# A change to a kernel

A Trainium2 kernel in raw Bass. Each change is traced through the code before it is run; then its result is given, and at the end why.

## The kernel

This version passes the check below. Parts that the changes do not touch are left out, as marked.

~~~python
from contextlib import ExitStack
import concourse.bass as bass
from concourse import mybir
F32 = mybir.dt.float32
F32R = mybir.dt.float32r
ALU = mybir.AluOpType
ACT = mybir.ActivationFunctionType
AX = mybir.AxisListType.X
P = 128
D = 256
KT = D // P
G = 4
W4 = G * P
H = 8
HD = D // H
HA = HD + 1
FF = 4 * D
FT = FF // P
LOGIT_SCALE = HD ** -0.5
# ... lines 20 to 25 left out
def wait_for(eng, sem, value):
    if isinstance(value, int) and value <= 0:
        return
    eng.wait_ge(sem, value)
def build(nc, x, adj, wq, bq, wk, bk, wv, bv, wo, bo, g1, b1, g2, b2, wf1, bf1, wf2, bf2,
          w1, as1, ad1, lg1, lb1, w2, as2, ad2, lg2, lb2, out):
    NG = x.shape[0]
    NC = NG // G
    assert x.shape[1:] == (P, D) and NC >= 4 and NC % 2 == 0
    adj_kept = nc.dram_tensor("adj_kept", [NC, P, G * P], F32, kind="Internal").ap()
    ctx = ExitStack()
    with ctx:
        def sb(name, shape, dt=F32):
            return ctx.enter_context(nc.sbuf_tensor(name, shape, dt))
        def sem(name):
            return ctx.enter_context(nc.semaphore(name))
        base_of_x = (nc.sbuf_base + 31) // 32 * 32
        x_all = sb("x_all", [P, NG * D])
        adj_in = [sb(f"adj_in{r}", [P, G, P]) for r in range(2)]
        ident = sb("ident", [P, P])
        neg_half = sb("neg_half", [P, G])
        zero_g = sb("zero_g", [P, G])
        eps_l0 = sb("eps_l0", [P, G])
        eps_l1 = sb("eps_l1", [P, G])
        whl, at_wf1 = {}, 0
        at_wq = (nc.sbuf_base + 31) // 32 * 32
        for name, kt, n in (("wq", KT, D), ("wk", KT, D), ("wv", KT, D), ("wf1", KT, FF),
# ... lines 53 to 55 left out
            whl[name] = [sb(f"{name}_{part}", [P, kt, n], F32R) for part in ("hi", "lo")]
        wo_sb = sb("wo_sb", [P, KT, D])
        bo_bc, bf2_bc, c1_bc, c2_bc = (sb(n, [P, D]) for n in ("bo_bc", "bf2_bc", "c1_bc", "c2_bc"))
        warm = sb("warm", [P, G])
        cols = sb("cols", [P, 40])
        bcol = sb("bcol", [P, 14])
        cb = sb("cb", [P, 1])
        turn_coef = sb("turn_coef", [P, 3])
        turn_const = sb("turn_const", [P, 3])
        own_row = sb("own_row", [P, 1])
        far_row = sb("far_row", [P, 1])
        row_sign = sb("row_sign", [P, 1])
        row_cap = sb("row_cap", [P, 1])
        half_row = sb("half_row", [P, 2])
        exp_bias = sb("exp_bias", [P, 1])
        st = sb("st", [P, G, 6])
        mv = sb("mv", [P, G, 2])
        ve = sb("ve", [P, G])
        rstd = sb("rstd", [P, G])
        neg_mr = sb("neg_mr", [P, G])
        xn = sb("xn", [P, G, D])
        xh = sb("xh", [P, KT, W4], F32R)
        xl = sb("xl", [P, KT, W4], F32R)
# ... lines 79 to 84 stand in the diff
                t = nc.alloc_sbuf_tensor_at(name, shape, dt, offset=at[0])
                n = 4
                for d in shape[1:]:
                    n *= d
                at[0] += (n + 31) // 32 * 32
                assert at[0] <= limit, name
                return t
            return alloc
        o = overlay(base_of_x + 10 * G * D * 4, base_of_x + NG * D * 4)
        stage = {"wq": o("s_wq", [P, KT, D]), "wk": o("s_wk", [P, KT, D]), "wv": o("s_wv", [P, KT, D]),
# ... lines 95 to 116 left out
        for name in ("w1", "w2"):
            stage[name] = o(f"s_{name}", [P, KT, D])
# ... lines 119 to 141 left out
        pp = [o(f"pp{r}", [P, G, P]) for r in range(H)]
# ... lines 143 to 154 left out
        CA, CB, CC, CD = 0, NC, 2 * NC, 3 * NC
        BK = ctx.enter_context(nc.psum_tensor("BK", [P, 8, 512], F32))
        F = [BK[:, 6, :], BK[:, 7, :]]
        LE = BK[:, 0:4, :].rearrange("p r (q n) -> p r q n", n=P)
        O_ps = BK[:, 4, 0:H * HA].rearrange("p (h c) -> p h c", c=HA)
        ROWS_PS = F[1]
        T_ps = [BK[:, 4 * r + 2, 0:2 * P] for r in range(2)]
        FC_ps = [BK[:, 4 * r + 3, 384:384 + G] for r in range(2)]
        def ln_bank(i, par, kt):
            return F[kt] if isinstance(i, int) and i == 1 else BK[:, 4 * (1 - par) + kt, :]
        AT_ps = BK[:, 4, 0:D]
        WO_ps = BK[:, 5, 0:D]
# ... lines 167 to 172 stand in the diff
        setup_act = sem("setup_act")
        setup_pool = sem("setup_pool")
        s_clear = sem("s_clear")
        x_in = [sem("x_in0"), sem("x_in1")]
        adj_ld = [sem("adj_ld0"), sem("adj_ld1")]
        ln_st, ln_mv, ln_ve, ln_rs, ln_xn, ln_t, ln_xh, ln_xl = (
            sem(n) for n in ("ln_st", "ln_mv", "ln_ve", "ln_rs", "ln_xn", "ln_t", "ln_xh", "ln_xl"))
        ln_mr = sem("ln_mr")
        ln_nm = sem("ln_nm")
        ln_ld = sem("ln_ld")
        adj_t = sem("adj_t")
        adj_st = [sem("adj_st0"), sem("adj_st1")]
        sp_gates = sem("sp_gates")
        a_et, a_ft, a_qk, a_qkev, a_v, a_vev = (sem(n) for n in ("a_et", "a_ft", "a_qk", "a_qkev", "a_v", "a_vev"))
        a_l, a_nm, a_e, a_tt, a_pt, a_o, a_rs, a_ri, a_att, a_at, a_ac, a_wo, a_x = (
            sem(n) for n in ("a_l", "a_nm", "a_e", "a_tt", "a_pt", "a_o", "a_rs", "a_ri", "a_att", "a_at", "a_ac",
                             "a_wo", "a_x"))
        a_xb = sem("a_xb")
        b_xb = sem("b_xb")
        c_xb, d_xb = sem("c_xb"), sem("d_xb")
        b_h, b_gh, b_gl, b_o, b_x = (sem(n) for n in ("b_h", "b_gh", "b_gl", "b_o", "b_x"))
        c_gt, c_st_done, c_bq, c_h, c_hb, c_one = (
            sem(n) for n in ("c_gt", "c_st_done", "c_bq", "c_h", "c_hb", "c_one"))
        c_pp, c_o, c_ev, c_rec, c_att, c_x = (sem(n) for n in ("c_pp", "c_o", "c_ev", "c_rec", "c_att", "c_x"))
        r_mn, r_far, r_sh, r_e, r_c, r_t, r_q = (sem(n) for n in ("r_mn", "r_far", "r_sh", "r_e", "r_c", "r_t", "r_q"))
        r_inv = [sem("r_inv0"), sem("r_inv1")]
        d_clear = sem("d_clear")
        d_h, d_hc, d_sd, d_t, d_mx, d_tb, d_ex, d_cp = (
            sem(n) for n in ("d_h", "d_hc", "d_sd", "d_t", "d_mx", "d_tb", "d_ex", "d_cp"))
        d_q, d_ft, d_fc, d_pp, d_o, d_rec, d_y = (sem(n) for n in ("d_q", "d_ft", "d_fc", "d_pp", "d_o", "d_rec", "d_y"))
        y_out = [sem("y_out0"), sem("y_out1")]
        C_START, Y_START = 1, 16
        EPS = {CA: eps_l0, CB: eps_l0, CC: eps_l1, CD: eps_l1}
        def nm_count(c, first):
            return c if first == CA else c - (CC - NC)
# ... lines 208 to 229 left out
        setup_at = {}
        block = ctx.enter_context(nc.Block())
        first_cols = [(g1, 8), (b1, 0), (bq, 2), (bk, 4), (bv, 6)]
        later_cols = [(g2, 10), (b2, 12), (bf1, 14), (lg1, 24), (lg2, 28), (lb1, 22), (lb2, 26)]
        @block.vector
        def _(dve):
# ... lines 236 to 240 left out
            def normalise(c, i, graphs=range(G)):
                dve.wait_ge(ln_rs, c + 1)
                wait_for(dve, ln_t, c * KT)
                for g in graphs:
                    dve.tensor_scalar(xn[:, g, :], xs(i, g), mv[:, g, 0:1], rstd[:, g:g + 1],
                                      ALU.subtract, ALU.mult).then_inc(ln_xn, 1)
            def ln_lo(c):
                for kt in range(KT):
                    dve.wait_ge(ln_xh, c * KT + kt + 1)
                    dve.tensor_tensor(xl[:, kt, :], F[kt][:], xh[:, kt, :].bitcast(F32), ALU.subtract).then_inc(ln_xl, 1)
# ... lines 251 to 257 left out
            def turned_lo(c):
                for kt in range(KT):
                    dve.wait_ge(ln_xh, c * KT + kt + 1)
                    dve.tensor_tensor(by_graph(xl[:, kt, :]), turned_rows(kt), by_graph(xh[:, kt, :].bitcast(F32)),
                                      ALU.subtract).then_inc(ln_xl, 1)
            steps = [0]
            def done(ins):
                steps[0] += 1
                ins.then_inc(setup_dve, 1)
            def settle():
                dve.wait_ge(setup_dve, steps[0])
            def split(name, gain_at):
                hi, lo, w = whl[name][0], whl[name][1], stage[name]
                kts = w.shape[1]
                for kt in range(kts):
                    if gain_at is None:
                        done(dve.tensor_copy(hi[:, kt, :], w[:, kt, :]))
                    else:
                        done(dve.tensor_scalar(hi[:, kt, :], w[:, kt, :], cols[:, gain_at + kt:gain_at + kt + 1], None, ALU.mult))
                settle()
                for kt in range(kts):
                    if gain_at is None:
                        done(dve.tensor_tensor(lo[:, kt, :], w[:, kt, :], hi[:, kt, :].bitcast(F32), ALU.subtract))
# ... lines 281 to 286 stand in the diff
            for g in range(G):
                if g == 2:
                    dve.wait_ge(x_in[0], 16)
# ... lines 290 to 312 stand in the diff
                settle()
                done(dve.tensor_copy(bv_wide[:], bv_col[:].unsqueeze(2).to_broadcast([P, KT, P])))
                setup_at["wide"] = steps[0]
            def setup_biases():
                dve.wait_ge(w_late, 16 * (len(later_cols) + 2))
                dve.wait_ge(setup_pe, 3)
                done(dve.tensor_tensor(bo_bc[:], BK[:, 5, 0:D], bo_bc[:], ALU.add))
                done(dve.tensor_tensor(bcol[:, 6:14], BK[:, 4, 6:14], cols[:, 14:22], ALU.add))
                setup_at["biases"] = steps[0]
            def setup_marks():
# ... lines 323 to 325 left out
                for n, b in enumerate((cols[:, 22:24], cols[:, 26:28])):
# ... lines 327 to 330 left out
                by_offset = [ident[:, n * 64:n * 64 + 64].rearrange("p (q o) -> p o q", q=2) for n in range(2)]
                by_quadrant = ident[:].rearrange("p (q o) -> p q o", q=2)
# ... lines 333 to 335 left out
                settle()
                done(dve.tensor_tensor(half_row[:], marks[:, 0:2], marks[:, 2:4], ALU.add))
                done(dve.tensor_tensor(marks[:, 6:7], marks[:, 4:5], marks[:, 5:6], ALU.add))
                settle()
                done(dve.tensor_tensor(marks[:, 7:8], half_row[:, 0:1], half_row[:, 1:2], ALU.add))
                done(dve.tensor_scalar(row_sign[:], marks[:, 6:7], -2.0, 1.0, ALU.mult, ALU.add))
                done(dve.tensor_scalar(row_cap[:], marks[:, 6:7], FACTOR_LIMIT, 1.0, ALU.mult, ALU.add))
                settle()
                done(dve.tensor_scalar(own_row[:], marks[:, 7:8], -1.0, None, ALU.mult))
                done(dve.tensor_tensor(far_row[:], marks[:, 6:7], marks[:, 7:8], ALU.add))
                done(dve.scalar_tensor_tensor(out=row_cap[:], in0=marks[:, 7:8], scalar=RATIO_LIMIT, in1=row_cap[:], op0=ALU.mult, op1=ALU.add))
            def setup_sums(layer, side):
                name, heads = (("w1", H), ("w2", 1))[layer]
                dve.wait_ge(w_l1, 16 * 6)
                settle()
                done(dve.tensor_tensor(prod[:], stage[name][:], a_bc[2 * layer + side][:].unsqueeze(1).to_broadcast([P, KT, D]), ALU.mult))
                settle()
                done(dve.tensor_reduce(wa[:, layer, side, :, 0:heads], prod[:].rearrange("p k (h d) -> p k h d", h=heads), AX, ALU.add))
            def setup_scores(layer):
                gain_at = (24, 28)[layer]
                settle()
                for side in range(2):
                    done(dve.tensor_tensor(wag[:, layer, side], wa[:, layer, side],
                                           cols[:, gain_at:gain_at + KT].unsqueeze(2).to_broadcast([P, KT, H]), ALU.mult))
                settle()
                if layer == 0:
                    for t in range(2):
                        for at, side, first_head in ((t, 0, 0), (66 + t, 0, 2), (64 + t, 1, 0), (2 + t, 1, 2)):
                            done(dve.tensor_scalar(wst[:, :, at:at + 33:32], wag[:, 0, side, :, 4 * t + first_head:4 * t + first_head + 2],
                                                   -0.8, None, ALU.mult))
                        for at, first_head in ((64 + t, 0), (2 + t, 2)):
                            heads = slice(4 * t + first_head, 4 * t + first_head + 2)
                            done(dve.tensor_tensor(wc[:, 0, :, at:at + 33:32], wa[:, 0, 0, :, heads], wa[:, 0, 1, :, heads], ALU.add))
                    for at in (8, 72):
                        done(dve.tensor_scalar(wst[:, :, at:at + H], wag[:, 0, 1], -1.0, None, ALU.mult))
                    settle()
                    hi, lo = whl["wst1"]
                    done(dve.tensor_copy(hi[:], wst[:]))
                    settle()
                    done(dve.tensor_tensor(lo[:], wst[:], hi[:].bitcast(F32), ALU.subtract))
                else:
                    done(dve.tensor_tensor(wc[:, 1, :, 0:P:32], wa[:, 1, 0, :, 0:1].to_broadcast([P, KT, G]),
                                           wa[:, 1, 1, :, 0:1].to_broadcast([P, KT, G]), ALU.add))
                    hi, lo = whl["w2"]
# ... lines 380 to 399 left out
            def a_ft_out(i, par):
                dve.wait_ge(a_et, i + 1)
                f = ft_sb[par][:].rearrange("p g n -> p (g n)")
                dve.scalar_tensor_tensor(out=f, in0=adj_tr[par][:], scalar=1.0 / 3.0, in1=f, op0=ALU.add, op1=ALU.mult).then_inc(a_ft, 1)
# ... lines 404 to 408 left out
            def a_pt_out(sp, par, pp, r):
                dve.wait_ge(a_tt, sp * 4 + (r + 1))
                f = ft_sb[par][:, 2 * pp:2 * pp + 2, :].unsqueeze(2).to_broadcast([P, 2, KT, P])
                dve.tensor_tensor(pt_sb[pp][:, 4 * r:4 * r + 4, :].rearrange("p (g t) n -> p g t n", t=KT),
                                  LE[:, r].rearrange("p (g t) n -> p g t n", t=KT), f, ALU.mult).then_inc(a_pt, 1)
            def a_norm(s):
# ... lines 415 to 420 left out
                dve.tensor_tensor(att[:].rearrange("p (h d) -> p h d", d=HD), O_ps[:, :, 0:HD],
                                  rinv[:].unsqueeze(2).to_broadcast([P, H, HD]), ALU.mult).then_inc(a_att, 1)
# ... lines 423 to 426 left out
            def a_stats(i, half, par, graphs):
# ... lines 428 to 435 left out
                for n in graphs:
                    stats(i + CA + 1, 0 if final else i + 1, n)
            def a_step(i, half, par):
                first, tail = (isinstance(i, int) and i == n for n in (0, NC))
                for pp in range(2):
# ... lines 441 to 445 left out
                    if pp == 0 and not first:
                        ln_lo(i + CA)
# ... lines 448 to 470 left out
                    if pp == 0 and not tail:
                        a_stats(i, half, par, (2, 3))
                        dve.wait_ge(ln_st, (i + CA + 2) * G)
                    if back:
                        a_resid(*((i - 2, 2) if pp == 0 else (i - 1, 0)), s - 2)
                    if pp == 0 and not tail:
                        aggr(i + CA + 1)
# ... lines 478 to 483 stand in the diff
            a_norm(NG - 2)
            a_resid(NC - 1, 1, NG - 3)
            a_norm(NG - 1)
            a_resid(NC - 1, 2, NG - 2)
            a_resid(NC - 1, 3, NG - 1)
            def b_step(i, half, par):
                final = isinstance(i, int) and i == NC - 1
                c = CC if final else CB + 1 if i == 0 else i + CB + 2
                for f in range(FT):
# ... lines 493 to 497 left out
                    dve.tensor_tensor(gl[:, f, :], gf[f % 2][:], gh[:, f, :].bitcast(F32), ALU.subtract).then_inc(b_gl, 1)
# ... lines 499 to 529 left out
                if final:
                    ln_lo(i + CB + 1)
                for g in range(G):
# ... lines 533 to 544 left out
                    dve.tensor_tensor(xs(i, g), BK[:, 4 + g % 2, 0:D], xs(i, g), ALU.add).then_inc(b_x, 1)
# ... lines 546 to 554 left out
            def row_shifts(i):
                dve.wait_ge(r_far, i + 1)
                dve.wait_ge(r_mn, i + 1)
                dve.scalar_tensor_tensor(out=row_sh[:], in0=row_mn[:], scalar=own_row[:, 0:1], in1=far_mx[:],
                                         op0=ALU.mult, op1=ALU.add).then_inc(r_sh, 1)
# ... lines 560 to 563 left out
            def hb_out(e, par, n):
                dve.wait_ge(c_h, e * 2 + n + 1)
                wait_for(dve, c_o, (e - 1) * H)
                dve.tensor_tensor(hb_view(par)[:, 2 * n:2 * n + 2, :, 0:HD],
                                  F[n][:].rearrange("p (g h d) -> p g h d", g=2, h=H),
                                  bq_sb[par][:, 2 * n:2 * n + 2, :].unsqueeze(3).to_broadcast([P, 2, H, HD]),
                                  ALU.mult).then_inc(c_hb, 1)
# ... lines 571 to 579 left out
            def lo_part(i, par):
                for kt in range(KT):
                    dve.wait_ge(ln_xh, (i + CC) * KT + kt + 1)
                    dve.tensor_tensor(xld[par][:, kt, :], BK[:, kt, :], xhd[par][:, kt, :].bitcast(F32), ALU.subtract).then_inc(ln_xl, 1)
            def c_scale(i, h):
# ... lines 585 to 587 left out
                dve.scalar_tensor_tensor(out=pp[h][:].rearrange("p g n -> p (g n)"), in0=BK[:, h % 4, :], scalar=1.0,
                                         in1=gt_all[:, bass.ds(i * W4, W4)], op0=ALU.max, op1=ALU.mult).then_inc(c_pp, 1)
# ... lines 590 to 593 left out
            def d_bias(i, par):
# ... lines 595 to 597 left out
                dve.scalar_tensor_tensor(out=turn_bias[:], in0=turn_coef[:], scalar=d_max[:, 0:1], in1=turn_const[:],
                                         op0=ALU.mult, op1=ALU.add).then_inc(d_tb, 1)
# ... lines 600 to 602 left out
            def d_scale(i, par):
# ... lines 604 to 606 left out
                for g in range(G):
                    dve.scalar_tensor_tensor(out=pp[0][:, g, :], in0=BK[:, 4 * par + g, 0:P], scalar=f_col[:, g:g + 1], in1=gts(i, g),
                                             op0=ALU.max, op1=ALU.mult).then_inc(d_pp, 1)
            def d_norms(i, half, par, first, last):
# ... lines 611 to 613 left out
                dve.reciprocal(crec[:, first:last + 1, 0:1], BK[:, 4 * par + first:4 * par + last + 1, D:D + 1]).then_inc(d_rec, 1)
                dve.wait_ge(d_rec, i * 3 + min(first, 2) + 1)
                for g in range(first, last + 1):
                    dve.wait_ge(d_xb, i * G + g + 1)
                    dve.scalar_tensor_tensor(out=y_sb[par][:, g, :], in0=BK[:, 4 * par + g, 0:D], scalar=crec[:, g, 0:1],
                                             in1=xs(i, g), op0=ALU.mult, op1=ALU.add).then_inc(d_y, 1)
            def d_lo(i, par, kt):
                dve.wait_ge(ln_xh, (i + CD) * KT + kt + 1)
                dve.tensor_tensor(xld[par][:, kt, :], ln_bank(i, par, kt), xhd[par][:, kt, :].bitcast(F32), ALU.subtract).then_inc(ln_xl, 1)
# ... lines 623 to 666 left out
            def c2_step(i, half, par):
                at = i if isinstance(i, int) else 2
                back, old = at >= 1, at >= 2
# ... lines 670 to 688 left out
                if more and at >= 1:
# ... lines 690 to 701 left out
        def _(sp):
            def gate(sem, value):
                if isinstance(value, int) and value <= 0:
                    return
                sp.wait_ge(sem, value)
# ... lines 707 to 717 left out
            def load_a(i, half, par):
                if i == 0:
                    for n, landed in ((0, x_half), (1, x_in[0])):
                        sp.dma_start(x_all[:, 2 * n * D:(2 * n + 2) * D].rearrange("p (g d) -> p g d", d=D),
                                     x[2 * n:2 * n + 2].rearrange("g p d -> p g d")).then_inc(landed, 16)
                    for w, name, landed in ((wq, "wq", w_q), (wk, "wk", w_k), (wv, "wv", w_v)):
                        sp.dma_start(stage[name][:], kp(w)).then_inc(landed, 16)
                    load_adj(i, par)
                    sp.dma_start(stage["wo"][:], kp(wo)).then_inc(w_out, 16)
                else:
                    gate(x_in[par], half * 16)
                    sp.dma_start(x_all[:, bass.ds(i * G * D, G * D)].rearrange("p (g d) -> p g d", d=D),
                                 x[bass.ds(i * G, G)].rearrange("g p d -> p g d")).then_inc(x_in[par], 16)
                    gate(adj_t, i - 1)
                    load_adj(i, par)
                if isinstance(i, int) and i == 1:
# ... lines 734 to 739 stand in the diff
                keep_adj(i, par)
                if par == 1 and not (isinstance(i, int) and i == 1):
                    sp.wait_ge(setup_dve, setup_at["biases"])
                    sp.wait_ge(setup_act, 2)
                    sp.wait_ge(setup_pool, 3)
                    sp.wait_ge(setup_pe, 3)
# ... lines 746 to 764 left out
            for w, name in ((w1, "w1"), (w2, "w2")):
                sp.dma_start(stage[name][:], kp(w)).then_inc(w_l1, 16)
            for n, a in enumerate((as1, ad1, as2, ad2)):
                sp.dma_start(a_bc[n][:], a.rearrange("h k -> (h k)").partition_broadcast(P)).then_inc(w_l1, 16)
# ... lines 769 to 784 left out
        def _(pool):
            pool.sem_inc(c_att, C_START)
            pool.sem_inc(c_x, C_START)
            pool.memset(ident[:], 0.0).then_inc(s_ident, 1)
# ... lines 789 to 793 left out
            pool.affine_select(out=ident[:], in_=ident[:], compare_op=ALU.not_equal, fill=1.0, base=0,
                               pattern=[[-1, P]], channel_multiplier=1).then_inc(s_ident, 1)
            for r in range(2):
                pool.memset(v_sb[r][:], 1.0).then_inc(s_clear, 1)
            def add_bias(i, first, bias, signal):
                for g in range(G):
                    pool.wait_ge(ln_xn, (i + first) * G + G)
# ... lines 801 to 807 stand in the diff
            def setup_lo(name, from_stage, hi_step):
                hi, lo = whl[name]
                n_out = stage[name].shape[2]
                pool.wait_ge(setup_act, hi_step)
                pool.tensor_tensor(lo[:, :, 0:n_out], (stage if from_stage else scaled)[name][:],
                                   hi[:, :, 0:n_out].bitcast(F32), ALU.subtract).then_inc(setup_pool, 1)
# ... lines 814 to 818 left out
            def neg_mean_of(c, first):
                pool.wait_ge(ln_rs, c + 1)
                pool.tensor_tensor(ve[:], mv[:, :, 0], rstd[:], ALU.mult).then_inc(ln_mr, 1)
                pool.wait_ge(ln_mr, nm_count(c, first))
                pool.tensor_tensor(neg_mr[:], zero_g[:], ve[:], ALU.subtract).then_inc(ln_nm, 1)
                pool.wait_ge(ln_nm, nm_count(c, first))
            rstd_of(0, EPS[CA])
            for first, last in ((CA, NC - 1), (CB, NC - 1), (CC, NC - 1), (CD, NC - 1)):
                def norms(i, half, par, first=first):
# ... lines 828 to 832 left out
                    if first == CB:
                        add_bias(i, CB, bf2_bc, b_xb)
                    if first == CA and not (isinstance(i, int) and i == 0):
                        add_bias(i, CA, bo_bc, a_xb)
# ... lines 837 to 854 left out
                    if first == CA and isinstance(i, int) and i == 0:
                        pool.wait_ge(w_ff, 32)
                        setup_gain("wf1", 10)
                        pool.wait_ge(setup_dve, setup_at["biases"])
                        add_bias(0, CA, bo_bc, a_xb)
                    if first == CA and isinstance(i, int) and i == 1:
# ... lines 861 to 871 left out
                def residual_share(i, par):
                    for g in range(G):
                        pool.wait_ge(c_rec, i + 1)
                        wait_for(pool, c_x, i * G + C_START)
                        pool.tensor_tensor(atc[:, g, :].rearrange("p (h d) -> p h d", d=HD),
                                           o_sb[par][:, g, :].rearrange("p (h c) -> p h c", c=HA)[:, :, 0:HD],
                                           crec[:, g, :].unsqueeze(2).to_broadcast([P, H, HD]), ALU.mult).then_inc(c_att, 1)
# ... lines 879 to 888 left out
                if first == CC:
                    pool.wait_ge(setup_dve, setup_at["all"])
                    pool.wait_ge(ln_xn, (CC + 1) * G)
                    rstd_of(CC + 1, EPS[CC])
                    neg_mean_of(CC + 1, CC)
                (looped if first == CC else chunks)(pool, norms)
                if first == CC:
                    residual_share(NC - 2, NC % 2)
                    residual_sum(NC - 2)
                    residual_share(NC - 1, (NC - 1) % 2)
# ... lines 899 to 915 stand in the diff
                act.activation(whl[name][0][:, :, 0:stage[name].shape[2]], (stage if from_stage else scaled)[name][:],
                               ACT.Copy).then_inc(setup_act, 1)
            def ln_hi(c):
                for kt in range(KT):
                    act.wait_ge(ln_t, c * KT + kt + 1)
                    act.activation(xh[:, kt, :], F[kt][:], ACT.Copy).then_inc(ln_xh, 1)
            def turned_hi(c):
                act.wait_ge(ln_ld, (c - CB) * 256)
                for kt in range(KT):
                    act.activation(by_graph(xh[:, kt, :]), turned_rows(kt), ACT.Copy).then_inc(ln_xh, 1)
            def a_adj(i, par):
                act.wait_ge(adj_t, i + 1)
                act.activation(ft_sb[par][:].rearrange("p g n -> p (g n)"), adj_tr[par][:], ACT.Exp,
                               bias=exp_bias[:, 0:1], scale=2.0).then_inc(a_et, 1)
            def a_qk_out(i, par, n):
                dst = (q_sb, k_sb)[n // 2][par][:, n % 2, :]
                act.wait_ge(a_qk, i * 4 + n + 1)
                act.activation(dst, F[(n + 1) % 2][:], ACT.Identity, bias=bcol[:, n:n + 1],
                               scale=LOGIT_SCALE if n < 2 else 1.0).then_inc(a_qkev, 1)
            def a_v_out(i, par, n):
                act.wait_ge(a_v, i * 2 + n + 1)
                for e in range(2):
                    r = act.activation(v_sb[par][:, (2 * n + e) * H * HA:(2 * n + e + 1) * H * HA].rearrange("p (h c) -> p h c", c=HA)[:, :, 0:HD],
                                       F[1 - n][:, e * D:(e + 1) * D].rearrange("p (h c) -> p h c", c=HD), ACT.Copy)
                r.then_inc(a_vev, 1)
            def a_exps(sp, r):
                if r % 2 == 0:
                    act.wait_ge(a_nm, sp * 2 + (r // 2 + 1))
                for q in range(4):
                    j = 4 * r + q
                    e = act.activation(e_sb[:, j, :], LE[:, r, q, :], ACT.Exp, bias=nmx[:, j:j + 1], scale=1.0)
                e.then_inc(a_e, 1)
            def a_att_copy(s):
                act.wait_ge(a_at, s + 1)
                wait_for(act, a_wo, s)
                act.activation(att_t[:], AT_ps, ACT.Copy).then_inc(a_ac, 1)
            def normalise(i, first, graphs):
# ... lines 953 to 961 left out
                for g in graphs:
                    act.activation(xn[:, g, :], xs(nxt, g), ACT.Identity, scale=rstd[:, g:g + 1],
                                   bias=neg_mr[:, g:g + 1]).then_inc(ln_xn, 1)
            def a_step(i, half, par):
                first, tail = (isinstance(i, int) and i == n for n in (0, NC))
                for pp in range(2):
                    s, sp = i * G + (2 * pp - G), i * 2 + (pp - 2)
                    back = not (isinstance(s, int) and s < 2)
                    if pp == 0:
                        ln_hi(i + CA)
                    if not first:
# ... lines 973 to 978 stand in the diff
                    if not first:
                        a_exps(sp, 1)
                    if pp == 1 and not tail:
                        a_qk_out(i, par, 3)
                    if back:
                        a_att_copy(s - 2)
                    if pp == 0 and not tail:
                        a_qk_out(i, par, 0)
                    if pp == 1 and not tail:
                        normalise(i, CA, (0, 1))
# ... lines 989 to 1003 left out
                    if not tail:
                        if pp == 0:
                            a_qk_out(i, par, 2)
                            if first:
                                a_adj(i, par)
                        else:
                            normalise(i, CA, (2, 3))
# ... lines 1011 to 1016 stand in the diff
            a_att_copy(NG - 1)
            def b_step(i, half, par):
                for f in range(FT):
                    act.wait_ge(b_h, i * FT + f + 1)
                    if f == 0:
                        wait_for(act, b_o, i * G)
                    wait_for(act, b_gl, i * FT + (f - 1))
                    act.activation(gf[f % 2][:], BK[:, f % 4, :], ACT.Gelu, bias=bcol[:, 6 + f:7 + f])
                    act.activation(gh[:, f, :], BK[:, f % 4, :], ACT.Gelu, bias=bcol[:, 6 + f:7 + f]).then_inc(b_gh, 1)
# ... lines 1026 to 1032 left out
                if isinstance(i, int) and i == NC - 1:
                    act.wait_ge(setup_dve, setup_at["all"])
# ... lines 1035 to 1060 left out
            def hi_part(i, par):
                for kt in range(KT):
                    act.wait_ge(ln_t, (i + CC) * KT + kt + 1)
                    act.activation(xhd[par][:, kt, :], BK[:, kt, :], ACT.Copy).then_inc(ln_xh, 1)
            def far_minima(i):
                act.wait_ge(r_mn, i + 1)
                wait_for(act, r_sh, i)
                for to, of in ((0, 64), (64, 0)):
                    r = act.activation(far_mx[to:to + 64, :], row_mn[of:of + 64, :], ACT.Identity, bias=cb[of:of + 64, 0:1],
                                       scale=far_row[of:of + 64, 0:1])
                r.then_inc(r_far, 1)
            def row_exps(i):
                act.wait_ge(r_sh, i + 1)
                wait_for(act, r_c, i)
                for g in range(G):
                    r = act.activation(row_e[:, g * P:(g + 1) * P], ROWS_PS[:, g * P:(g + 1) * P], ACT.Exp, bias=row_sh[:, g:g + 1],
                                       scale=row_sign[:, 0:1])
                r.then_inc(r_e, 1)
            def inverse_rows(i, par, t):
                act.wait_ge(r_c, i + 1)
                wait_for(act, r_q, i * 2 - 1 + t)
                for to, of in ((0, 64), (64, 0)):
                    r = act.activation(inv[t][to:to + 64, :], row_c[par][of:of + 64, :], ACT.Copy, scale=half_row[of:of + 64, t:t + 1])
                r.then_inc(r_inv[t], 1)
            def d_hi(i, par, kt):
                act.wait_ge(ln_t, (i + CD) * KT + kt + 1)
                act.activation(xhd[par][:, kt, :], ln_bank(i, par, kt), ACT.Copy).then_inc(ln_xh, 1)
            def d_h_out(i, par, g):
                act.wait_ge(d_h, i * G + g + 1)
                act.activation(hc[par][:, g, 0:D], BK[:, 4 * par + g, 0:D], ACT.Copy).then_inc(d_hc, 1)
            def d_columns(i, par, n):
                act.wait_ge(d_h, i * G + 2 * n + 2)
                act.activation(sd[:, :, 64 * n:64 * n + 64:32],
                               BK[:, 4 * par + 2 * n:4 * par + 2 * n + 2, D:D + 2].rearrange("p g k -> p k g"), ACT.Copy).then_inc(d_sd, 1)
            def d_exps(i, par):
                for n, (dst, at, scale) in enumerate(((b_row, 0, 0.8), (e_row, P, 1.0), (f_row, P, 0.2))):
                    act.wait_ge(d_tb, i + 1)
                    wait_for(act, d_ft, i)
                    act.activation(dst[:], T_ps[par][:, at:at + P], ACT.Exp, bias=turn_bias[:, n:n + 1], scale=scale).then_inc(d_ex, 1)
            def d_f_out(i, par):
                act.wait_ge(d_ft, i + 1)
                wait_for(act, d_pp, i * G)
                act.activation(f_col[:], FC_ps[par], ACT.Copy).then_inc(d_fc, 1)
            def bq_out(i, par):
# ... lines 1105 to 1107 left out
                act.activation(bq_sb[par][:], row, ACT.Copy).then_inc(c_bq, 1)
                act.activation(hb_view(par)[:, :, :, HD], row, ACT.Copy).then_inc(c_one, 1)
            def c_out_copy(i, par, k):
# ... lines 1111 to 1114 left out
                act.activation(o_sb[par][:, :, first * HA:(first + heads) * HA],
                               BK[:, 4 + (par + k) % 2, 0:G * heads * HA].rearrange("p (g c) -> p g c", g=G), ACT.Copy).then_inc(c_ev, 1)
# ... lines 1117 to 1155 left out
        def _(pe):
            def three(dst, w_hi, w_lo, m_hi, m_lo, start, stop):
                pe.matmul(dst, w_hi, m_hi, start=start, stop=False)
                pe.matmul(dst, w_hi, m_lo, start=False, stop=False)
                return pe.matmul(dst, w_lo, m_hi, start=False, stop=stop)
            def wide(dst, name, at):
                hi, lo = whl[name]
                for kt in range(KT):
                    r = three(dst, hi[:, kt, at:at + P], lo[:, kt, at:at + P], xh[:, kt, :], xl[:, kt, :], kt == 0, kt == KT - 1)
                return r
            def tall(dst, name, g, start, par=0):
                hi, lo = whl[name]
                for kt in range(KT):
                    n = slice(g * P, (g + 1) * P)
                    pe.matmul(dst, xhd[par][:, kt, n], hi[:, kt, :], start=start and kt == 0, stop=False, skip_group_check=True)
                    pe.matmul(dst, xld[par][:, kt, n], hi[:, kt, :], start=False, stop=False, skip_group_check=True)
                    r = pe.matmul(dst, xhd[par][:, kt, n], lo[:, kt, :], start=False, stop=(kt == KT - 1), skip_group_check=True)
                return r
            def ln_turn(c, banks=F):
                pe.wait_ge(ln_xn, c * G + G)
                for kt in range(KT):
                    for g in range(G):
                        r = pe.transpose(banks[kt][:, g * P:(g + 1) * P], xn[:, g, kt * P:(kt + 1) * P], ident[:])
                    r.then_inc(ln_t, 1)
            def bias_column(dst, w, m, b_at):
                for kt in range(KT):
                    r = pe.matmul(dst, w[:, kt, m:m + P], cols[:, b_at + kt:b_at + kt + 1],
# ... lines 1183 to 1189 stand in the diff
                        r = bias_column(BK[:, 4, 2 * n + m:2 * n + m + 1], stage[name], m * P, 0)
                r.then_inc(setup_pe, 1)
            def setup_values():
                pe.wait_ge(setup_dve, setup_at["projections"])
                pe.wait_ge(w_v, 16)
                for m in range(KT):
                    r = bias_column(BK[:, 4, 4 + m:5 + m], stage["wv"], m * P, 0)
                r.then_inc(setup_pe, 1)
            def broadcast_row(dst, wide_b, name):
                for kt in range(KT):
                    r = pe.matmul(dst, wide_b[:, kt, :], stage[name][:, kt, :],
                                  start=(kt == 0), stop=(kt == KT - 1), skip_group_check=True)
                return r
            def setup_biases():
# ... lines 1204 to 1210 stand in the diff
                r.then_inc(setup_pe, 1)
            def setup_constants():
                pe.wait_ge(setup_dve, setup_at["scores"])
                pe.wait_ge(ln_xl, (NC - 1 + CB) * KT + 2)
                for layer, b_at in ((0, 22), (1, 26)):
                    bias_column(F[1][:, layer:layer + 1], wc[:, layer], 0, b_at)
# ... lines 1217 to 1223 stand in the diff
            def a_vproj(i, g):
                n, e = g // 2, g % 2
                pe.wait_ge(a_qkev, i * 4 + 3 + n)
                r = tall(F[1 - n][:, e * D:(e + 1) * D], "wv", g, e == 0)
                if e == 1:
                    r.then_inc(a_v, 1)
            def a_logits(sp, i, par, pp):
# ... lines 1231 to 1240 left out
            def a_turn(sp, r):
                pe.wait_ge(a_e, sp * 4 + (r + 1))
                for q in range(4):
                    m = pe.transpose(LE[:, r, q, :], e_sb[:, 4 * r + q, :], ident[:])
                m.then_inc(a_tt, 1)
            def a_av(s, sp, i, par, pp, g):
# ... lines 1247 to 1249 left out
                for h in range(H):
                    j, at = 4 * (h % 4) + 2 * g + h // 4, ((2 * pp + g) * H + h) * HA
                    for c in range(4):
                        rows = slice(c * HD, (c + 1) * HD)
                        m = pe.matmul(O_ps[rows, h, :], pt_sb[pp][:, j, rows], v_sb[par][:, at:at + HA],
                                      start=True, stop=True, tile_position=(0, c * HD))
                m.then_inc(a_o, 1)
            def a_attn_turn(s):
                pe.wait_ge(a_att, s + 1)
                for kt in range(KT):
                    m = pe.transpose(AT_ps[:, kt * P:(kt + 1) * P], att[:, kt * P:(kt + 1) * P], ident[:])
# ... lines 1261 to 1267 left out
            def a_step(i, half, par):
                first, tail = (isinstance(i, int) and i == n for n in (0, NC))
                for pp in range(2):
# ... lines 1271 to 1274 left out
                    if isinstance(i, int) and i == 1 and pp == 1:
                        pe.wait_ge(setup_dve, setup_at["biases"])
                    if not first:
                        a_logits(sp, i - 1, 1 - par, pp)
                    if pp == 0:
# ... lines 1280 to 1282 left out
                        ln_turn(i + CA)
# ... lines 1284 to 1289 left out
                    if not tail:
                        if pp == 0:
                            if first:
                                pe.wait_ge(setup_dve, setup_at["wq"])
# ... lines 1294 to 1319 left out
                    if not tail:
                        if pp == 0:
                            if first:
                                pe.wait_ge(setup_dve, setup_at["wk"])
                            a_proj(i, 2)
                            if first:
                                setup_values()
# ... lines 1327 to 1332 stand in the diff
            a_av(NG - 2, NG // 2 - 1, NC - 1, 1, 1, 0)
            a_out(NG - 3)
            a_attn_turn(NG - 2)
            a_av(NG - 1, NG // 2 - 1, NC - 1, 1, 1, 1)
            a_out(NG - 2)
            a_attn_turn(NG - 1)
            a_out(NG - 1)
            def b_step(i, half, par):
                pe.wait_ge(ln_xl, (i + CB) * KT + 2)
                for f in range(FT):
                    wait_for(pe, b_gh, i * FT + (f - 3))
                    wide(BK[:, f % 4, :], "wf1", f * P).then_inc(b_h, 1)
                if isinstance(i, int) and i == NC - 1:
                    pe.wait_ge(setup_dve, setup_at["all"])
                    ln_turn(i + CB + 1)
                hi, lo = whl["wf2"]
                for g in range(G):
                    dst = BK[:, 4 + g % 2, 0:D]
                    n = slice(g * P, (g + 1) * P)
                    wait_for(pe, b_x, i * G + (g - 1))
                    for f in range(FT):
                        pe.wait_ge(b_gl, i * FT + f + 1)
                        pe.matmul(dst, gh[:, f, n], hi[:, f, :], start=(f == 0), stop=False)
                        pe.matmul(dst, gl[:, f, n], hi[:, f, :], start=False, stop=False)
                        r = pe.matmul(dst, gh[:, f, n], lo[:, f, :], start=False, stop=(f == FT - 1))
# ... lines 1358 to 1366 left out
            def c1_turn(i):
                wait_for(pe, c_pp, (i - 2) * H + 6)
                ln_turn(i + CC, [BK[:, kt, :] for kt in range(KT)])
            def d_ln_turn(i, par, kt):
                pe.wait_ge(ln_xn, (i + CD) * G + G)
                pe.wait_ge(ln_xl, (i + CD) * KT)
                for g in range(G):
                    r = pe.transpose(ln_bank(i, par, kt)[:, g * P:(g + 1) * P], xn[:, g, kt * P:(kt + 1) * P], ident[:])
                r.then_inc(ln_t, 1)
            def c_st(i, kt, par):
                pe.wait_ge(ln_xl, (i + CC) * KT + 2)
                hi, lo = whl["wst1"]
                r = three(ROWS_PS[:], hi[:, kt, :], lo[:, kt, :], xhd[par][:, kt, :], xld[par][:, kt, :], kt == 0, kt == KT - 1)
                if kt == KT - 1:
                    r.then_inc(c_st_done, 1)
            def row_turn(i, par):
                pe.wait_ge(r_c, i + 1)
                for g in range(G):
                    r = pe.transpose(ROWS_PS[:, g * P:(g + 1) * P], row_c[par][:, g * P:(g + 1) * P], ident[:])
                r.then_inc(r_t, 1)
            def ratios(i, par, t):
                pe.wait_ge(r_inv[t], i + 1)
                wait_for(pe, c_pp, i * H + 4 * t)
                for g in range(G):
                    n = slice(g * P, (g + 1) * P)
                    for r in range(4):
                        rows = slice(r * 32, r * 32 + 4)
                        m = pe.matmul(BK[:, r, n], inv[t][rows, n], row_c[par][rows, n], start=True, stop=True, tile_position=(r * 32, 0))
                m.then_inc(r_q, 1)
            def c_av(i, par, h):
# ... lines 1397 to 1404 left out
                for g in range(G):
                    at = (g * heads + h - first) * HA
# ... lines 1407 to 1463 left out
            def d_h_of(i, par, g):
                hi, lo = whl["w2"]
                dst, n = BK[:, 4 * par + g, 0:D + 2], slice(g * P, (g + 1) * P)
# ... lines 1467 to 1481 left out
            def d_outer(i, par):
# ... lines 1483 to 1491 left out
                pe.matmul(FC_ps[par], f_row[:], ident[:, 0:P:32], start=True, stop=True).then_inc(d_ft, 1)
            def d_av(i, par, g):
                pe.wait_ge(d_pp, i * G + g + 1)
                pe.matmul(BK[:, 4 * par + g, 0:D + 1], pp[0][:, g, :], hc[par][:, g, :], start=True, stop=True).then_inc(d_o, 1)
# ... lines 1496 to 1539 left out
~~~

## The check

Each version is built for the chip and then run in the instruction-level simulator with its race detector on. The run must end, and the outputs must be finite and agree with the reference within bounds. A version can fail by a data race, a semaphore race, a deadlock, NaN or inf, wrong values, a read of memory that it has not written, or a refusal by the build. The simulator fills memory that was never written with NaN and refuses most reads of bytes that still belong to an earlier tile.

## Change 1, to the kernel above

~~~diff
--- before.py
+++ after.py
@@ -79,6 +79,7 @@
         REGION = 60 * 1024
         base_of_region = (nc.sbuf_base + 31) // 32 * 32
         sb("region", [P, REGION // 4 + 8])
+        col_rows = [sb(f"col_rows{n}", [P, P]) for n in range(2)]
         def overlay(base, limit):
             at = [base]
             def alloc(name, shape, dt=F32):
@@ -167,6 +168,7 @@
         w_q, w_k, w_v, w_out, w_ff, w_l1, w_cols, w_late = (
             sem(n) for n in ("w_q", "w_k", "w_v", "w_out", "w_ff", "w_l1", "w_cols", "w_late"))
         x_half = sem("x_half")
+        rows_clear, rows_turned, w_hi = sem("rows_clear"), sem("rows_turned"), sem("w_hi")
         s_ident = sem("s_ident")
         setup_dve = sem("setup_dve")
         setup_pe = sem("setup_pe")
@@ -281,6 +283,15 @@
                     else:
                         done(dve.scalar_tensor_tensor(out=lo[:, kt, :], in0=w[:, kt, :], scalar=cols[:, gain_at + kt:gain_at + kt + 1],
                                                       in1=hi[:, kt, :].bitcast(F32), op0=ALU.mult, op1=ALU.subtract))
+            def split_lo(name, gain_at, n):
+                hi, lo = whl[name]
+                for kt in range(KT):
+                    dve.wait_ge(w_hi, n * KT + kt + 1)
+                    done(dve.scalar_tensor_tensor(out=lo[:, kt, :], in0=stage[name][:, kt, :], scalar=cols[:, gain_at + kt:gain_at + kt + 1],
+                                                  in1=hi[:, kt, :].bitcast(F32), op0=ALU.mult, op1=ALU.subtract))
+                setup_at[name] = steps[0]
+            for n in range(2):
+                dve.memset(col_rows[n][:], 0.0).then_inc(rows_clear, 1)
             done(dve.memset(exp_bias[:], LOG_3_4 - 1.0))
             setup_at["constants"] = steps[0]
             dve.wait_ge(x_half, 16)
@@ -290,23 +301,24 @@
                 stats(0, 0, g)
             dve.wait_ge(ln_st, G)
             aggr(0)
-            dve.wait_ge(w_cols, 16 * len(first_cols))
-            dve.wait_ge(w_q, 16)
-            split("wq", 8)
-            setup_at["wq"] = steps[0]
+            dve.wait_ge(rows_turned, 1)
+            done(dve.tensor_copy(cols[:, 0:10], BK[:, 5, D:D + 10]))
+            setup_at["cols"] = steps[0]
             normalise(0, 0)
+            settle()
+            split_lo("wq", 8, 0)
+            ln_lo(CA)
             dve.wait_ge(setup_pe, 1)
             done(dve.tensor_tensor(bcol[:, 0:4], BK[:, 4, 0:4], cols[:, 2:6], ALU.add))
             settle()
             done(dve.tensor_scalar(bcol[:, 0:2], bcol[:, 0:2], LOGIT_SCALE, None, ALU.mult))
             setup_at["projections"] = steps[0]
-            ln_lo(CA)
-            dve.wait_ge(w_k, 16)
-            split("wk", 8)
-            setup_at["wk"] = steps[0]
-            dve.wait_ge(w_v, 16)
-            split("wv", 8)
-            setup_at["wv"] = steps[0]
+            split_lo("wk", 8, 1)
+            split_lo("wv", 8, 2)
+            def late_columns():
+                dve.wait_ge(rows_turned, 2)
+                done(dve.tensor_copy(cols[:, 10:30], BK[:, 5, D + P + 10:D + P + 30]))
+                setup_at["late"] = steps[0]
             def value_bias():
                 dve.wait_ge(setup_pe, 2)
                 done(dve.tensor_tensor(bv_col[:], BK[:, 4, 4:6], cols[:, 6:8], ALU.add))
@@ -478,6 +490,8 @@
                     if pp == 0 and first:
                         value_bias()
                         a_ft_out(i, par)
+                    if pp == 1 and first:
+                        late_columns()
             adj_turn(0, 0)
             chunks(dve, a_step)
             a_step(NC, NC // 2, 0)
@@ -734,6 +748,12 @@
                     sp.wait_ge(w_cols, 16 * len(first_cols))
                     for w, name in ((wf1, "wf1"), (wf2, "wf2")):
                         sp.dma_start(stage[name][:], kp(w)).then_inc(w_ff, 16)
+                    for dst, r in ((bo_bc, bo), (bf2_bc, bf2)):
+                        sp.dma_start(dst[:], r.partition_broadcast(P)).then_inc(w_late, 16)
+                    sp.wait_ge(rows_clear, 2)
+                    for vec, at in later_cols:
+                        n = vec.shape[0] // P
+                        sp.dma_start(col_rows[1][at:at + n, :], vec.rearrange("(k p) -> k p", p=P)).then_inc(w_late, 16)
             def a_step(i, half, par):
                 if not (isinstance(i, int) and i == NC - 1):
                     load_a(i + 1, half + par, 1 - par)
@@ -801,7 +821,7 @@
                     pool.tensor_tensor(xs(i, g), xs(i, g), bias[:], ALU.add).then_inc(signal, 1)
             def setup_gain(name, gain_at):
                 w = stage[name]
-                pool.wait_ge(w_late, 16 * (len(later_cols) + 2))
+                pool.wait_ge(setup_dve, setup_at["late"])
                 pool.tensor_tensor(scaled[name][:], w[:],
                                    cols[:, gain_at:gain_at + KT].unsqueeze(2).to_broadcast([P, KT, w.shape[2]]),
                                    ALU.mult).then_inc(setup_pool, 1)
@@ -899,17 +919,17 @@
                     residual_sum(NC - 1)
         @block.scalar
         def _(act):
-            def load_columns(vectors, signal):
-                for vec, at in vectors:
-                    n = vec.shape[0] // P
-                    with nc.allow_non_contiguous_dma("a vector as columns"):
-                        act.dma_start(cols[:, at:at + n], vec.rearrange("(k p) -> p k", p=P)).then_inc(signal, 16)
-            load_columns(first_cols, w_cols)
+            act.wait_ge(rows_clear, 1)
+            for vec, at in first_cols:
+                n = vec.shape[0] // P
+                act.dma_start(col_rows[0][at:at + n, :], vec.rearrange("(k p) -> k p", p=P)).then_inc(w_cols, 16)
             act.wait_ge(s_ident, 6)
             act.activation(warm[:], zero_g[:], ACT.Exp)
-            for dst, r in ((bo_bc, bo), (bf2_bc, bf2)):
-                act.dma_start(dst[:], r.partition_broadcast(P)).then_inc(w_late, 16)
-            load_columns(later_cols, w_late)
+            def weight_hi(name, landed):
+                act.wait_ge(setup_dve, setup_at["cols"])
+                act.wait_ge(landed, 16)
+                for kt in range(KT):
+                    act.activation(whl[name][0][:, kt, :], stage[name][:, kt, :], ACT.Copy, scale=cols[:, 8 + kt:9 + kt]).then_inc(w_hi, 1)
             def setup_hi(name, from_stage, after_pool):
                 act.wait_ge(setup_pool, after_pool)
                 act.wait_ge(w_ff, 32)
@@ -973,6 +993,8 @@
                         a_exps(sp, 0)
                     if pp == 0 and not tail:
                         if first:
+                            weight_hi("wk", w_k)
+                            weight_hi("wv", w_v)
                             act.wait_ge(setup_dve, setup_at["projections"])
                         else:
                             a_adj(i, par)
@@ -1011,6 +1033,7 @@
                             a_v_out(i, par, 1)
             act.wait_ge(setup_dve, setup_at["constants"])
             act.wait_ge(s_clear, 2)
+            weight_hi("wq", w_q)
             chunks(act, a_step)
             a_step(NC, NC // 2, 0)
             a_att_copy(NG - 2)
@@ -1183,7 +1206,7 @@
                                   start=(kt == 0), stop=(kt == KT - 1), skip_group_check=True)
                 return r
             def setup_projections():
-                pe.wait_ge(w_cols, 16 * len(first_cols))
+                pe.wait_ge(setup_dve, setup_at["cols"])
                 for n, (name, landed) in enumerate((("wq", w_q), ("wk", w_k))):
                     pe.wait_ge(landed, 16)
                     for m in range(KT):
@@ -1204,7 +1227,7 @@
                 pe.wait_ge(setup_dve, setup_at["wide"])
                 pe.wait_ge(w_out, 16)
                 pe.wait_ge(w_ff, 32)
-                pe.wait_ge(w_late, 16 * (len(later_cols) + 2))
+                pe.wait_ge(setup_dve, setup_at["late"])
                 broadcast_row(BK[:, 5, 0:D], bv_wide, "wo")
                 for m in range(FT):
                     r = bias_column(BK[:, 4, 6 + m:7 + m], stage["wf1"], m * P, 12)
@@ -1217,7 +1240,16 @@
                 for n, name in enumerate(("w1", "w2")):
                     r = broadcast_row(F[0][:, n * D:(n + 1) * D], lb_wide[n], name)
                 r.then_inc(setup_pe, 1)
+            def turn_rows(n, landed, count):
+                pe.wait_ge(landed, count)
+                pe.transpose(BK[:, 5, D + n * P:D + (n + 1) * P], col_rows[n][:], ident[:]).then_inc(rows_turned, 1)
+            def turn_idle(count):
+                for _ in range(count):
+                    pe.transpose(BK[:, 3, 0:P], ident[:], ident[:])
             pe.wait_ge(s_ident, 6)
+            turn_idle(20)
+            turn_rows(0, w_cols, 16 * len(first_cols))
+            turn_idle(12)
             def a_proj(i, n):
                 wait_for(pe, *(((ln_xl, (i + CA) * KT + 2)), (ln_xl, (i + CA) * KT + 2), (a_qkev, i * 4 + 1), (a_qkev, i * 4 + 2))[n])
                 wide(F[(n + 1) % 2][:], ("wq", "wk")[n // 2], (n % 2) * P).then_inc(a_qk, 1)
@@ -1327,6 +1359,8 @@
                                 pe.wait_ge(setup_dve, setup_at["wv"])
                         else:
                             a_vproj(i, 3)
+                            if first:
+                                turn_rows(1, w_late, 16 * (len(later_cols) + 2))
             for i in range(NC):
                 a_step(i, i // 2, i % 2)
             a_step(NC, NC // 2, 0)
~~~

### Trace

1. The diff by hunk. Two SBUF tensors `col_rows0/1` [P, P] are added (512 B per partition each). Semaphores `rows_clear`, `rows_turned`, `w_hi` are added. DVE gets `split_lo` and two memsets. DVE setup now copies `cols[:, 0:10]` from bank 5, takes only the lo halves of wq/wk/wv, and runs `ln_lo(CA)` earlier. `late_columns` copies `cols[:, 10:30]` at the end of step 0. SP takes over `bo_bc`, `bf2_bc` and the later vectors. Pool `setup_gain` waits on "late". ACT loads the first vectors as rows and writes hi halves in `weight_hi`. PE gets `turn_rows` (bank 5), `turn_idle` (bank 3), and changed waits in the setup functions.

2. Space and semaphores. Growth is 1 KiB per partition, and the total cannot be formed because NG is not shown. `region` is allocated before the new tensors, so `base_of_region` still names its start. The three new names leave the visible list under the 256 on the core, of which some are reserved.

3. Rows and indices. First vectors: b1 0, bq 2, bk 4, bv 6, g1 8, two rows each, so rows 0 to 9 of `col_rows[0]`. Five DMAs give `w_cols` = 80. Later: g2 10-11, b2 12-13, bf1 14-21 (FF/P = 8), lb1 22, lg1 24, lb2 26, lg2 28-29, so rows 10 to 29. The transpose of row at+k gives column at+k with element k*128+p on partition p, the old layout. Turn 0 fills bank 5 columns 256:384 and the copy reads 256:266. Turn 1 fills 384:512 and the copy reads 394:414 into `cols[:, 10:30]`. Both fit one bank.

4. Are all 128 rows written before PE reads them? The memsets clear both tensors. ACT waits `rows_clear` 1, and the first memset is the first increment of the one in-order queue. SP waits 2. PE waits `w_cols` 80, or `w_late` 16*9 = 144: two broadcasts plus seven vectors. Each wait is for the total, so mixing partial increments of several DMAs cannot satisfy it early. No NaN enters the transpose.

5. Bank 5 between engines. PE turn 0 increments `rows_turned` to 1 on the transpose itself and DVE reads after it. PE then writes bank 3 in `turn_idle(12)`, not bank 5. `setup_projections` waits for `setup_at["cols"]`, so turn 1, later on the PE queue, follows the DVE read. After turn 1, the next printed bank 5 write is `setup_biases`, which waits for "late", the completion of the second DVE read. The first `a_out` (s = 2 gives index 0, i = 1, pp = 1) is behind `pe.wait_ge(setup_dve, setup_at["biases"])`. Ordered.

6. Does a transpose clear accumulation bits under an open group? The Trainium skill says first_mm clears the whole bank's bits over the written quadrants. In bank 5 each group is issued whole by PE: `broadcast_row` runs both kt together, with no turn between. `turn_idle` writes bank 3 before `LE` groups exist, nobody reads it, and PE matmuls complete in order. `ident` is ready after `s_ident` 6.

7. The hi and lo hand-over. ACT order is wq before `chunks`, then wk, wv in step 0, giving `w_hi` 1,2 / 3,4 / 5,6. DVE waits n*KT+kt+1: 1,2 / 3,4 / 5,6, matching. DVE lost its own waits on `w_q`, `w_k`, `w_v`, yet each `w_hi` step comes after ACT's `wait_ge(landed, 16)`, so the stage is landed. DVE's read of `cols` is behind `settle()`, ACT's behind "cols". PE reads hi and lo after `setup_at["wq"]`, "wk" or "wv", which follow `w_hi`, so the ACT writes are covered. ACT.Copy with a column scale is legal here as `inverse_rows` shows, and lo = w*g - hi uses whatever hi was rounded to.

8. Startup cycle? DVE waits `rows_turned` 1, which needs PE, `w_cols`, the ACT DMAs and `rows_clear` 1, issued by DVE before. DVE normalises chunk 0, then waits `w_hi` 1; ACT has "cols" and needs only the `w_q` DMA. `ln_lo(0)` waits `ln_xh` 1: ACT enters step 0 and runs `ln_hi` first, needing `ln_t` from PE, which needs `ln_xn` 4, already given. `setup_projections` on either side of `ln_turn` waits only for "cols" and DMAs. Then `setup_pe` 1 lets DVE finish "projections", and ACT, after wk and wv hi, waits for it. No cycle.

9. Early `ln_lo` and banks. ACT reads F[0] then F[1]; DVE reads F[kt] after `ln_xh` kt+1. The bias columns lie in bank 4, and `a_proj(0, 0)` writes F[1] only after `ln_xl` 2. DVE reads bank 4 columns 0:4 before "projections", and `setup_values` writes bank 4 after it. The exchanged order creates no shared bank access.

10. Late path. SP reaches `load_a(1)` from step 0 with `gate(x_in[1], 0)` and `gate(adj_t, 0)` open, waits `w_cols` 80 and `rows_clear` 2, then issues nine DMAs. PE turn 1 follows `a_vproj(0, 3)`, needing `a_qkev` 4 and "wv". ACT reaches `a_qk_out` 3 without "late". Pool waits "late" in `setup_gain`, printed after the chunk 1 norms lines, so ACT's normalise is presumably fed first; those lines are left out. DVE reaches `late_columns` after `value_bias`, which needs `setup_pe` 2.

11. Could PE `setup_biases` stand before turn 1? Its call is left out. The printed wait for "biases" at i = 1, pp = 1 fits a call in step 1, and nothing printed puts it earlier. This cannot be closed from the printed text, but no line shows a cycle.

12. Readers that lost a direct wait. `add_bias(0, CA, bo_bc)` waits for "biases", whose DVE work waited for `w_late` 144; this covers `bf2_bc` too. DVE reading `cols[:, 14:22]` waits `setup_pe` 3, and PE gave that after waiting "late", so the DVE copy has landed. `setup_constants` and `setup_scores` come later still. Stage reuse by later x loads is behind "biases", which follows every `w_hi`.

13. Weighing. No certain fault is found. The riskiest new access is turn 1 with its DVE read in bank 5; `pe.wait_ge(setup_dve, setup_at["late"])` in `setup_biases` closes the next write. The remaining doubt is the hidden call place in step 11 and the unseen space total. The forecast is that the version passes.

Verdict before the run: it passes the check (chance of passing: 84 in 100).

### Result

The version passed the check. It also gave the right result on a Trainium2 chip.

## Why change 1 passed

A near version failed with a data race:

~~~text
PsumBankConflict: PSUM bank conflict (core 0): DVE READ(BK) and the earlier PE WRITE(BK) both use PSUM bank 5, partitions 0-31, and nothing orders them: the earlier instruction is PE instruction #33 and engine DVE is only synchronized with PE instructions through #21.
Prior Instruction I-8544 :  PE Matmult out=[dt.float32@BK_set+2560:[[4096, 128], [1, 128]]] in=[dt.float32@ident_set:[[128, 128], [1, 128]], dt.float32@ident_set:[[128, 128], [1, 128]]] start_tensor_calc=True stop_tensor_calc=True is_transpose=True tile_size=(128, 128) tile_position=(0, 0) 
[cut]
~~~

From that version to this one:

~~~diff
--- before.py
+++ after.py
@@ -1246,5 +1246,5 @@
             def turn_idle(count):
                 for _ in range(count):
-                    pe.transpose(BK[:, 5, 0:P], ident[:], ident[:])
+                    pe.transpose(BK[:, 3, 0:P], ident[:], ident[:])
             pe.wait_ge(s_ident, 6)
             turn_idle(20)
~~~

The tightest place is DVE's first read of bank 5, `dve.tensor_copy(cols[:, 0:10], BK[:, 5, D:D + 10])`. It waits only for `rows_turned` 1, the increment on `turn_rows(0, ...)`.

PE runs on after that increment into `turn_idle(12)`, and nothing holds those transposes until DVE has read. They are harmless because `turn_idle` writes `BK[:, 3, 0:P]`, in another bank.

In the near version they wrote `BK[:, 5, 0:P]`. The columns did not overlap the read, but the bank did. The message's numbers fit: 20 idle transposes plus the row transpose make 21, "synchronized with PE instructions through #21", and 12 more end at "PE instruction #33". DVE READ in bank 5 and PE WRITE in bank 5 were unordered.

The deciding rule is the Trainium skill's page on PSUM: TensorE and VectorE must not access one bank and quadrant at once, even at disjoint columns. The message applies the same rule.

The other bank 5 writes are ordered. `turn_rows(1, ...)` comes after `setup_projections`, which waits for `setup_at["cols"]`. The matmuls of `broadcast_row(BK[:, 5, 0:D], bv_wide, "wo")` in `setup_biases` wait for `setup_at["late"]`, after DVE's second read.

The trace in hindsight. The forecast was right. Step 5 decided it: PE goes on to "bank 3 in `turn_idle(12)`, not bank 5", which is exactly the line that differs from the near version. Only one detail is false, in step 10: SP does not wait for `rows_clear` 2 before all nine DMAs. The two broadcasts into `bo_bc` and `bf2_bc` are issued before `sp.wait_ge(rows_clear, 2)`, and only the seven row loads into `col_rows[1]` come after it. This is harmless, since only those seven write a cleared tensor. The recounts hold: `w_cols` 80, `w_late` 144 from nine DMAs, `w_hi` 1 to 6. Step 13 names turn 1 as the riskiest access, while the near version failed at turn 0's read against the idle transposes. Steps 10 and 11 rested on left-out lines: the place of Pool's norms and the call of `setup_biases`. Both the simulator and the chip run ended with the right result, which settles the open doubts about a startup cycle and the unseen space total for this build.

To carry over. When filler or warm-up matmuls are added on PE, find every PSUM read that waits for an earlier PE increment and check that the filler issued after it writes a different bank or quadrant, or waits until that read has completed, since disjoint columns of the same bank and quadrant do not help.
